# A change to a kernel

A Trainium2 kernel in raw Bass. Each change is traced through the code before it is run; then its result is given, and at the end why.

## The inputs

From the reference program:

~~~python
kernel_name = 'mk_perceiver_d1_seqx_r2_05b1f0'
~~~

The reference program's inputs, by name, type and shape:

~~~text
x: float32 [32, 32, 512]
ctx_1024: float32 [32, 257, 512]
mask_1x1xSxS2_ik0: int32 [1, 1, 32, 257]
L0_xattn_W_q: float32 [512, 512]
L0_xattn_b_q: float32 [512]
L0_xattn_W_k: float32 [512, 512]
L0_xattn_b_k: float32 [512]
L0_xattn_W_v: float32 [512, 512]
L0_xattn_b_v: float32 [512]
L0_xattn_W_o: float32 [512, 512]
L0_xattn_b_o: float32 [512]
L0_attn_Wq: float32 [512, 512]
L0_attn_Wk: float32 [512, 512]
L0_attn_Wv: float32 [512, 512]
L0_attn_Wg: float32 [512, 512]
L0_attn_bg: float32 [512]
L0_attn_Wo: float32 [512, 512]
L0_attn_bo: float32 [512]
L0_attn_ln_gamma: float32 [512]
L0_attn_ln_beta: float32 [512]
L0_ffn_W1: float32 [2048, 512]
L0_ffn_b1: float32 [2048]
L0_ffn_W2: float32 [512, 2048]
L0_ffn_b2: float32 [512]
~~~

## The kernel

This version passes the check below. Parts that the changes do not touch are left out, as marked.

~~~python
from contextlib import ExitStack
import numpy as np
import concourse.bass as bass
from concourse import mybir
ALU = mybir.AluOpType
ACT = mybir.ActivationFunctionType
AX_X = mybir.AxisListType.X
F32 = mybir.dt.float32
F32R = mybir.dt.float32r
BF16 = mybir.dt.bfloat16
I32 = mybir.dt.int32
RADD = bass.bass_isa.ReduceOp.add
P = 128
# ... lines 14 to 19 left out
T = B * S // P
SPT = P // S
FF = 2048
FC = FF // P
# ... lines 24 to 30 left out
def build_block(nc, x, ctx_t, last_t, mask, ident, decay,
                w_xq, w_xk, w_xv, w_xo, w_q, w_k, w_v, w_g, w_o, w_1, w_2,
                b_xq, b_xk, b_xv, b_xo, b_g, b_o, gamma, beta, b_1, b_2, last_values, out):
    with ExitStack() as stack:
# ... lines 35 to 39 left out
        def sem(name):
            return stack.enter_context(nc.semaphore(name))
        K = 1024
        X = sb("X", [T, D], F32, 0)
        w1q = sb("w1q", [C, FF], BF16, 16 * K)
        w2q = sb("w2q", [FC, D], BF16, 32 * K)
# ... lines 46 to 71 left out
        R = U + 80 * K
        END = 229344 - BASE
        wk, wv = pair("wk", [C, D], U), pair("wv", [C, D], U + 16 * K)
        qT = [sb(f"qT{half}", [C, 512], F32, U + (32 + 16 * half) * K) for half in range(2)]
        OT = sb("OT", [C, B * S], F32, U + 64 * K)
        row_xo = sb("row_xo", [D], F32, U + 64 * K)
        xT = [pair(f"xT{half}", [C, 512], R + 16 * K * half) for half in range(2)]
# ... lines 79 to 105 left out
        row_b1 = sb("row_b1", [FF], F32, U)
# ... lines 107 to 116 left out
        h_sb, hq = sb("h_sb", [FF], F32, R + 48 * K), sb("hq", [FF], BF16, R + 56 * K)
        hqT = sb("hqT", [FC, P], BF16, R + 60 * K)
        yq, yqT = sb("yq", [D], BF16, R + 74 * K), sb("yqT", [C, P], BF16, R + 75 * K)
        assert R + 76 * K <= END
        bank = [stack.enter_context(nc.psum_tensor(f"bank{i}", [P, 512], F32)) for i in range(8)]
        bank_b = {i: bank[i][:, :].bitcast(BF16) for i in (0, 5, 6)}
        x_landed, ident_landed, small_landed = (
            [sem(f"x{k}_landed") for k in range(T // 2)], sem("ident_landed"), sem("small_landed"))
        stage_landed = [sem("stage0_landed"), sem("stage1_landed")]
        weights_high, weights_low = sem("weights_high"), sem("weights_low")
        placed_landed = {"v": sem("v_landed"), "g": sem("g_landed")}
        placed_high, placed_low, b1_landed = sem("placed_high"), sem("placed_low"), sem("b1_landed")
        inputs_set, exponents_set, residual_biased = sem("inputs_set"), sem("exponents_set"), sem("residual_biased")
        x_stats, x_moments, x_veps, x_rstd = sem("x_stats"), sem("x_moments"), sem("x_veps"), sem("x_rstd")
        x_scaled, x_turned, xT_high, xT_low = sem("x_scaled"), sem("x_turned"), sem("xT_high"), sem("xT_low")
        last_projected, last_kept, last_stored = sem("last_projected"), sem("last_kept"), sem("last_stored")
        q_projected, q_kept = sem("q_projected"), sem("q_kept")
        context_landed, context_high, context_split = sem("context_landed"), sem("context_high"), sem("context_split")
        last_landed, queries_picked = [sem("last0_landed"), sem("last1_landed")], sem("queries_picked")
        keys_projected, keys_kept = sem("keys_projected"), sem("keys_kept")
        values_projected, values_kept = sem("values_projected"), sem("values_kept")
        scores_ready, scores_masked, exps_ready = sem("scores_ready"), sem("scores_masked"), sem("exps_ready")
        sums_inverted, mixed_summed = sem("sums_inverted"), sem("mixed_summed")
        probs_turned, probs_kept = sem("probs_turned"), sem("probs_kept")
        last_weighed, mixed, mixed_kept = sem("last_weighed"), sem("mixed"), sem("mixed_kept")
        mixed_turned, OT_kept = sem("mixed_turned"), sem("OT_kept")
        ffn_landed = [sem("ffn0_landed"), sem("ffn1_landed")]
        ffn_summed, ffn_step, ffn_scaled = sem("ffn_summed"), sem("ffn_step"), sem("ffn_scaled")
        o_high, o_low, o_projected, o_added = sem("o_high"), sem("o_low"), sem("o_projected"), sem("o_added")
        rows_landed = sem("rows_landed")
        t_stats, t_moments, t_veps, t_rstd = sem("t_stats"), sem("t_moments"), sem("t_veps"), sem("t_rstd")
        t_scaled, t_turned, tT_high, tT_low = sem("t_scaled"), sem("t_turned"), sem("tT_high"), sem("tT_low")
        t_projected, qkv_kept = sem("t_projected"), sem("qkv_kept")
        gates_biased, tanh_ready, gates_ready = sem("gates_biased"), sem("tanh_ready"), sem("gates_ready")
        qk_turned, tqT_kept, tkT_kept = sem("qk_turned"), sem("tqT_kept"), sem("tkT_kept")
        s_ready, s_decayed, retained = sem("s_ready"), sem("s_decayed"), sem("retained")
        rT_kept, r_turned = sem("rT_kept"), sem("r_turned")
        r_stats, r_moments, r_veps, r_rstd = sem("r_stats"), sem("r_moments"), sem("r_veps"), sem("r_rstd")
        r_scaled, r_shifted, r_gated = sem("r_scaled"), sem("r_shifted"), sem("r_gated")
        g_turned, gT_high, gT_low = sem("g_turned"), sem("gT_high"), sem("gT_low")
        r_projected, r_added, t_rebiased = sem("r_projected"), sem("r_added"), sem("t_rebiased")
        y_stats, y_moments, y_veps, y_rstd = sem("y_stats"), sem("y_moments"), sem("y_veps"), sem("y_rstd")
        y_scaled, y_step, y_rounded, y_ready = sem("y_scaled"), sem("y_step"), sem("y_rounded"), sem("y_ready")
        y_turned, yT_kept = sem("y_turned"), sem("yT_kept")
# ... lines 161 to 167 stand in the diff
        def later(n):
            return not isinstance(n, int) or n >= 1
        def hold(dve, place, signal, value):
            dve.wait_ge(signal, value)
            dve.memset(carrier[:, place:place + 1], 0.0)
        def chunked(w):
            return w.rearrange("(c p) n -> p c n", p=P)
        def product(pe, to, left, right):
            for c in range(C):
                for i, j in ((0, 0), (0, 1), (1, 0)):
                    last = pe.matmul(to, left(i, c), right(j, c), start=(c == 0 and i + j == 0),
                                     stop=(c == C - 1 and i == 1))
            return last
        staged_weights = [(w_xq, wxq), (w_xk, wk), (w_xv, wv), (w_xo, wxo)] + [
            (w, wt[n]) for w, n in ((w_q, "q"), (w_k, "k"), (w_o, "o"))]
        small = [(bxq[:, :], b_xq), (bxk[:, :], b_xk), (bxv[:, :], b_xv),
                 (lastT[:, :, :], last_t.rearrange("c p b -> p c b")),
                 (row_xo[:, :], b_xo.unsqueeze(0).broadcast_to([P, D]))]
        small += [(mask_i[S * j:S * (j + 1), :], mask) for j in range(HG)]
        tail_rows = [(dec[:, :, :, :], decay)]
        tail_rows += [(r[:, :], v.unsqueeze(0).broadcast_to([P, D])) for r, v in (
            (row_gamma, gamma), (row_beta, beta), (row_bg, b_g), (row_bo, b_o), (row_b2, b_2))]
        def staged_ready(eng, n):
            eng.wait_ge(stage_landed[n % 2], 16 * (n // 2 + 1))
        O_BANK = (0, 1, 7)
# ... lines 193 to 198 stand in the diff
                if n >= 2:
                    sp.wait_ge(weights_low, n - 1)
                    if n == 4:
                        sp.wait_ge(last_projected, 1)
                sp.dma_start(stage[n % 2][:, :, :], chunked(staged_weights[n][0])).then_inc(stage_landed[n % 2], 16)
            def load_tokens(k):
                part = slice(2 * k, 2 * k + 2)
                sp.dma_start(X[:, part, :], x.rearrange("(t p) d -> p t d", p=P)[:, part, :]).then_inc(x_landed[k], 16)
            load_tokens(0)
            load_tokens(1)
            load_weight(0)
            load_tokens(2)
            load_tokens(3)
            load_weight(1)
            load_weight(2)
            sp.wait_ge(inputs_set, 2)
            sp.dma_start(raw[:, :, 0:KEYS], ctx_t[:, :, 0, :].rearrange("c p k -> p c k")).then_inc(context_landed, 16)
            sp.wait_ge(last_kept, 2 * C - 1)
            sp.dma_start(last_values, vlast[0:B, :].rearrange("b (j w) -> b j w", j=HG)).then_inc(last_stored, 16)
            sp.wait_ge(last_stored, 16)
            def load_last(b, par):
                sp.dma_start(v_last[par][:, :, :],
                             last_values[bass.ds(b, 1), :, :].rearrange("b j w -> (b j) w").unsqueeze(1).broadcast_to(
                                 [HG, S, C * DH])).then_inc(last_landed[par], 16)
            load_last(0, 0)
            def load(b, par):
                sp.wait_ge(context_split, b)
                sp.dma_start(raw[:, :, 0:KEYS],
                             ctx_t[:, :, bass.ds(b, 1), :].rearrange("c p b k -> p c (b k)")).then_inc(context_landed, 16)
                if later(b - 1):
                    sp.wait_ge(last_weighed, b - 1)
                load_last(b, par)
            load(1, 1)
            with sp.Fori(1, B // 2) as i:
                load(2 * i, 0)
                load(2 * i + 1, 1)
            sp.wait_ge(ffn_step, 24)
            load_weight(3)
            load_weight(4)
            sp.wait_ge(queries_picked, B)
            for w, n in ((w_v, "v"), (w_g, "g")):
                sp.dma_start(placed[n][:, :, :], chunked(w)).then_inc(placed_landed[n], 16)
            load_weight(5)
            load_weight(6)
            sp.wait_ge(OT_kept, B)
            for dst, src in tail_rows:
# ... lines 245 to 253 stand in the diff
            def turn_x(t):
                pe.wait_ge(x_scaled, t + 1)
                if t >= 2:
                    pe.wait_ge(xT_low, t - 1)
                for c in range(C):
                    last = pe.transpose(bank[t % 2][:, c * P:(c + 1) * P], xn[:, t % 2, c * P:(c + 1) * P], idf[:, :])
                last.then_inc(x_turned, 1)
            def project_queries(n):
                half, g = n // C, n % C
                if g == 0:
                    pe.wait_ge(xT_low, (half + 1) * C)
                if n >= C:
                    pe.wait_ge(q_kept, n - C + 1)
                product(pe, bank[4 + n % 4][:, :], lambda i, c: wxq[i][:, c, g * P:(g + 1) * P],
                        lambda j, c: xT[half][j][:, c, :]).then_inc(q_projected, 1)
            pe.wait_ge(ident_landed, 16)
            for t in range(C):
                turn_x(t)
            pe.wait_ge(weights_low, 1)
            for k in range(2):
                project_queries(k)
                turn_x(4 + 2 * k)
                turn_x(5 + 2 * k)
            project_queries(2)
            project_queries(3)
            pe.wait_ge(small_landed, 16 * len(small))
            project_queries(4)
            project_queries(5)
            staged_ready(pe, 2)
            for c in range(C):
                last = pe.matmul(bank[3][0:B, :], lastT[:, c, :], stage[0][:, c, :], start=(c == 0), stop=(c == C - 1))
            last.then_inc(last_projected, 1)
            project_queries(6)
            project_queries(7)
            pe.wait_ge(weights_low, 3)
            def project_keys(b, par):
                pe.wait_ge(context_split, b + 1)
                for m in range(C):
                    if m == 0 and later(b):
                        pe.wait_ge(keys_kept, 4 * b)
                    if m in (1, 2) and later(b):
                        pe.wait_ge(values_kept, 2 * b - 2 + m)
                    if m == 3:
# ... lines 297 to 299 left out
            def project_values(b, par, half):
                pe.wait_ge(keys_kept, 4 * b + 2 + half)
                product(pe, bank[1 + half][:, :], lambda i, c: ctxs[par][i][:, c, half * P:(half + 1) * P],
# ... lines 303 to 313 left out
            def turn(b):
                pe.wait_ge(exps_ready, 4 * b + 4)
                for half in range(2):
                    for g in range(C):
                        last = pe.transpose(bank[4 + half][:, g * P:(g + 1) * P],
                                            probs[:, g, half * P:(half + 1) * P], idf[:, :])
                    last.then_inc(probs_turned, 1)
            def mix(b, par):
                pe.wait_ge(probs_kept, 2 * b + 2)
                pe.wait_ge(values_kept, 2 * b + 2)
                if later(b):
                    pe.wait_ge(OT_kept, b)
                for g in range(C):
                    for half in range(2):
                        for j in range(HG):
                            h = HG * g + (j - g) % HG
                            last = pe.matmul(bank[3][DH * j:DH * (j + 1), g * DH:(g + 1) * DH],
                                             pT[:, half, g, j * S:(j + 1) * S], vals[:, par, half, h * DH:(h + 1) * DH],
                                             start=(half == 0), stop=(half == 1))
# ... lines 333 to 336 left out
            def sequence(b, par):
                project_keys(b, par)
                if later(b - 1):
                    turn_mixed(b - 2)
                project_values(b, par, 0)
                if later(b):
# ... lines 343 to 345 left out
                if later(b):
# ... lines 347 to 350 left out
            with pe.Fori(1, B // 2) as i:
# ... lines 352 to 358 left out
                        lambda j, c: wxo[j][:, c, :]).then_inc(o_projected, 1)
            turn_mixed(B - 2)
            pe.wait_ge(weights_low, 4)
            pe.wait_ge(values_kept, 2 * B)
            project_output(0)
            project_output(1)
            turn(B - 1)
            project_output(2)
            mix(B - 1, 1)
            project_output(3)
            turn_mixed(B - 1)
            project_output(4)
            project_output(5)
            def turn_tokens(t):
                pe.wait_ge(t_scaled, t + 1)
                if later(t):
                    pe.wait_ge(gates_biased, t)
                for c in range(C):
                    last = pe.transpose(bank[2][:, c * P:(c + 1) * P], tn[:, c * P:(c + 1) * P], idf[:, :])
                last.then_inc(t_turned, 1)
            def project_tokens(t, n, ffn=True):
                if isinstance(t, int) and t == 0:
                    pe.wait_ge(*((weights_low, 5), (weights_low, 6), (placed_low, 1), (placed_low, 2))[n])
                    if n < 2:
                        pe.wait_ge(o_added, T - 1 + n)
                if n == 0:
                    pe.wait_ge(tT_low, t + 1)
                    if ffn:
                        pe.wait_ge(yT_kept, t - 1)
                if n == 1 and later(t):
                    pe.wait_ge(s_decayed, 4 * t)
                if n == 2 and ffn:
                    pe.wait_ge(h_biased, 4 * (t - 2) + 3)
                if n == 3 and later(t):
                    pe.wait_ge(gT_low, t)
                product(pe, bank[QKVG_BANK[n]][:, :], lambda i, c: tT[i][:, c, :],
                        lambda j, c: wt["qkvg"[n]][j][:, c, :]).then_inc(t_projected, 1)
            def turn_queries_keys(t):
                for n, source in enumerate((q_sb, k_sb)):
                    pe.wait_ge(qkv_kept, 3 * t + 1 + n)
                    for c in range(C):
                        last = pe.transpose(bank[n][:, c * P:(c + 1) * P], source[:, c * P:(c + 1) * P], idf[:, :])
                    last.then_inc(qk_turned, 1)
            def retention_scores(t, down, more):
# ... lines 403 to 410 stand in the diff
                        last = pe.matmul(bank[S_BANK[j]][:, g * P:(g + 1) * P], tkT[rows, g, :], tqT[rows, g, :],
                                         start=True, stop=True)
                        if g == C - 1:
                            last.then_inc(s_ready, 1)
            def retain(t):
                if later(t):
                    pe.wait_ge(r_added, t)
                pe.wait_ge(s_decayed, 4 * t + 4)
                for g in range(C):
                    for j in range(HG):
                        h = HG * g + j
                        last = pe.matmul(bank[4][DH * j:DH * (j + 1), g * P:(g + 1) * P],
                                         v_sb[:, h * DH:(h + 1) * DH], s_sb[:, j, g, :], start=True, stop=True)
                last.then_inc(retained, 1)
            def turn_retained(t, fed):
                if later(fed):
                    pe.wait_ge(ffn_biased, fed)
                pe.wait_ge(rT_kept, t + 1)
                for c in range(C):
                    last = pe.transpose(bank[7][:, c * P:(c + 1) * P], rT_sb[:, c, :], idf[:, :])
                last.then_inc(r_turned, 1)
            def turn_gated(t):
                pe.wait_ge(r_gated, t + 1)
                for c in range(C):
                    last = pe.transpose(bank[2][:, c * P:(c + 1) * P], r_sb[:, c * P:(c + 1) * P], idf[:, :])
                last.then_inc(g_turned, 1)
            def project_gated(t, to, ffn=True):
                pe.wait_ge(gT_low, t + 1)
                if isinstance(t, int) and t == 0:
                    pe.wait_ge(weights_low, 7)
                if ffn:
                    pe.wait_ge(h_biased, 4 * t)
                product(pe, bank[to][:, :], lambda i, c: gT[i][:, c, :],
                        lambda j, c: wt["o"][j][:, c, :]).then_inc(r_projected, 1)
            def turn_quantised(t):
                pe.wait_ge(y_ready, t + 1)
                for c in range(C):
                    last = pe.transpose(bank_b[0][:, c * P:(c + 1) * P], yq[:, c * P:(c + 1) * P], idb[:, :])
                last.then_inc(y_turned, 1)
            def feed_up(t, quarters):
                pe.wait_ge(yT_kept, t + 1)
                for n in quarters:
                    for c in range(C):
                        last = pe.matmul(bank[UP_BANK[n]][:, :], yqT[:, c, :], w1q[:, c, n * 512:(n + 1) * 512],
                                         start=(c == 0), stop=(c == C - 1))
                    last.then_inc(hidden, 1)
            def turn_hidden(t):
                for half in range(2):
                    pe.wait_ge(h_ready, 2 * t + 1 + half)
                    for c in range(FC // 2):
                        f = half * FC // 2 + c
                        last = pe.transpose(bank_b[5 + half][:, c * P:(c + 1) * P], hq[:, f * P:(f + 1) * P], idb[:, :])
                    last.then_inc(h_turned, 1)
# ... lines 464 to 470 stand in the diff
            def tail(t, back=True, down=True, more=True):
                project_tokens(t, 0, down)
                project_tokens(t, 1, down)
                if back:
                    turn_gated(t - 1)
                project_tokens(t, 2, down)
# ... lines 477 to 484 stand in the diff
                    feed_down(t - 2)
                if more:
                    turn_tokens(t + 1)
                if back:
                    turn_quantised(t - 1)
                retain(t)
                if back:
                    feed_up(t - 1, (0, 1))
                turn_retained(t, 0 if not down else t - 1 if more else t - 2)
                if back:
                    feed_up(t - 1, (2, 3))
            turn_tokens(0)
            project_output(T - 2)
            pe.wait_ge(OT_kept, B)
            project_output(T - 1)
            tail(0, back=False, down=False)
            tail(1, down=False)
            with pe.Fori(2, T - 1) as t:
                tail(t)
            tail(T - 1, more=False)
            pe.wait_ge(h_biased, 4 * (T - 2) + 2)
            turn_hidden(T - 3)
            pe.wait_ge(r_scaled, T)
            feed_down(T - 3, range(FC // 2))
            turn_gated(T - 1)
            feed_down(T - 3, range(FC // 2, FC))
            project_gated(T - 1, 1, False)
            turn_hidden(T - 2)
            feed_down(T - 2, range(FC // 2), 2)
            turn_quantised(T - 1)
            feed_down(T - 2, range(FC // 2, 3 * FC // 4), 2)
            pe.wait_ge(h_biased, 4 * (T - 1))
            feed_up(T - 1, range(4))
            feed_down(T - 2, range(3 * FC // 4, FC), 2)
            turn_hidden(T - 1)
            pe.wait_ge(ffn_biased, T - 2)
            feed_down(T - 1)
        @block.scalar
        def _(act):
            act.dma_start(idf[:, :], ident).then_inc(ident_landed, 16)
            for dst, src in small:
                act.dma_start(dst, src).then_inc(small_landed, 16)
            def split_weight(n):
# ... lines 528 to 533 left out
            def keep_queries(n):
                half, g = n // C, n % C
                act.wait_ge(q_projected, n + 1)
                act.activation(qT[half][:, g, :], bank[4 + n % 4][:, :], ACT.Identity,
# ... lines 538 to 570 left out
            def keep_values(b, par, half):
                act.wait_ge(values_projected, 2 * b + half + 1)
                act.activation(vals[:, par, half, :], bank[1 + half][:, :], ACT.Copy).then_inc(values_kept, 1)
            def keep_turned(b):
                for half in range(2):
                    act.wait_ge(probs_turned, 2 * b + half + 1)
                    act.activation(pT[:, half, :, :], bank[4 + half][:, :].rearrange("p (g n) -> p g n", g=C), ACT.Copy).then_inc(probs_kept, 1)
            def sequence(b, par):
                if later(b):
# ... lines 580 to 582 left out
                if later(b):
# ... lines 584 to 588 left out
                if later(b):
# ... lines 590 to 598 left out
            with act.Fori(1, C + 1) as i:
# ... lines 600 to 603 left out
            with act.Fori(C + 1, B // 2 - 1) as i:
# ... lines 605 to 607 left out
            act.wait_ge(queries_picked, B)
            split_weight(3)
            sequence(B - 1, 1)
            def tokens_high(t):
                act.wait_ge(t_turned, t + 1)
                act.activation(tT[0][:, :, :], bank[2][:, :].rearrange("p (c n) -> p c n", c=C), ACT.Copy).then_inc(tT_high, 1)
            def output_high(k):
                part = slice(256 * k, 256 * k + 256)
                if k == T // 2 - 1:
                    act.wait_ge(OT_kept, B)
                act.activation(oT[0][:, :, part], OT[:, :, part], ACT.Copy).then_inc(o_high, 1)
            def split_placed(n):
                act.wait_ge(placed_landed[n], 16)
                act.activation(wt[n][0][:, :, :], placed[n][:, :, :], ACT.Copy).then_inc(placed_high, 1)
            act.wait_ge(keys_projected, C * B)
            act.wait_ge(OT_kept, B - 4)
            output_high(0)
            for g in range(C):
                exponentiate(B - 1, g)
            output_high(1)
            output_high(2)
            keep_turned(B - 1)
            act.wait_ge(values_projected, 2 * B)
            split_weight(4)
            output_high(3)
            split_placed("v")
            tokens_high(0)
            act.wait_ge(o_low, T // 2)
            split_weight(5)
            act.wait_ge(mixed, B)
            split_placed("g")
            def keep_projected(t, n):
                act.wait_ge(t_projected, 4 * t + n + 1)
                act.activation((q_sb, k_sb, v_sb)[n][:, :], bank[QKVG_BANK[n]][:, :], ACT.Copy).then_inc(qkv_kept, 1)
            def keep_queries_keys(t):
                for n, (to, kept) in enumerate(((tqT, tqT_kept), (tkT, tkT_kept))):
                    act.wait_ge(qk_turned, 2 * t + n + 1)
                    act.activation(to[:, :, :], bank[n][:, :].rearrange("p (c n) -> p c n", c=C), ACT.Copy).then_inc(kept, 1)
            def activate_hidden(t, n):
                act.wait_ge(h_biased, 4 * t + n + 1)
                part = h_sb[:, n * 512:(n + 1) * 512]
                act.activation(part, part, ACT.Gelu).then_inc(h_active, 1)
            def gated_high(t):
                act.wait_ge(g_turned, t + 1)
# ... lines 652 to 658 stand in the diff
                act.wait_ge(y_turned, t + 1)
                act.activation(yqT[:, :, :], bank_b[0][:, 0:D].rearrange("p (c n) -> p c n", c=C), ACT.Copy).then_inc(yT_kept, 1)
            def tail(t, back=True, down=True, more=True):
                if down:
                    for n in range(4):
                        activate_hidden(t - 2, n)
                keep_projected(t, 0)
                keep_projected(t, 1)
                if back:
# ... lines 668 to 676 stand in the diff
                    tokens_high(t + 1)
                if back:
                    keep_quantised(t - 1)
                act.wait_ge(retained, t + 1)
                act.activation(rT_sb[:, :, :], bank[4][:, :].rearrange("p (g n) -> p g n", g=C), ACT.Copy).then_inc(rT_kept, 1)
            act.wait_ge(o_projected, T)
            split_weight(6)
            tail(0, back=False, down=False)
            tail(1, down=False)
            with act.Fori(2, T - 1) as t:
                tail(t)
            tail(T - 1, more=False)
            activate_hidden(T - 2, 0)
            activate_hidden(T - 2, 1)
            keep_hidden(T - 3, 0)
            keep_hidden(T - 3, 1)
            activate_hidden(T - 2, 2)
            activate_hidden(T - 2, 3)
            gated_high(T - 1)
            keep_hidden(T - 2, 0)
            keep_hidden(T - 2, 1)
            keep_quantised(T - 1)
            for n in range(4):
                activate_hidden(T - 1, n)
            keep_hidden(T - 1, 0)
            keep_hidden(T - 1, 1)
        @block.gpsimd
        def _(pool):
            pool.memset(minus_half[:, :], -0.5).then_inc(exponents_set, 1)
            pool.memset(minus_one[:, :], -1.0).then_inc(exponents_set, 1)
            pool.memset(eps_ln[:, :], ATT_EPS).then_inc(exponents_set, 1)
            pool.memset(eps_retention[:, :], RET_EPS).then_inc(exponents_set, 1)
            pool.wait_ge(exponents_set, 4)
            def invert_deviation(norm, eps, n, n_moments, moments, veps, rstd, t):
                _, mom, ve, rs = norm
                pool.wait_ge(moments, n_moments)
                pool.tensor_tensor(ve[:, 0:n], mom[:, 0:n, 1], eps[:, 0:n], ALU.add).then_inc(veps, 1)
                pool.wait_ge(veps, t + 1)
                pool.tensor_tensor(rs[:, 0:n], ve[:, 0:n], minus_half[:, 0:n], ALU.pow).then_inc(rstd, 1)
            for k in range(T // 2):
                part = [v[:, 2 * k:2 * k + 2] for v in x_norm]
                invert_deviation(part, eps_ln, 2, 2 * k + 2, x_moments, x_veps, x_rstd, k)
            pool.wait_ge(small_landed, 16 * len(small))
# ... lines 720 to 723 left out
            def pick_queries(b, par, half):
                if later(b - 1):
                    pool.wait_ge(scores_ready, 4 * (b - 1))
                pool.tensor_copy(qs[par][:, :, :],
                                 qT[half][:, :, bass.ds(b * S - 512 * half, S)]).then_inc(queries_picked, 1)
# ... lines 729 to 740 left out
            def scale_weights():
                steps = (
# ... lines 743 to 745 left out
                    lambda: pool.tensor_scalar(w_scale[:, :], w_total[:, :], 1.0 / (FF * D), QUANT_EPS, ALU.mult, ALU.max),
# ... lines 747 to 774 left out
            for n in range(8, 16):
                half = (2 * n - 6) // 16
                pick_queries(2 * n - 6, 0, half)
                quantise_chunk(n, lambda: pick_queries(2 * n - 5, 1, half))
            with pool.Fori(13, B // 2) as i:
# ... lines 780 to 796 left out
            with pool.Fori(1, T - 1) as t:
# ... lines 798 to 802 left out
        def _(dve):
# ... lines 804 to 827 left out
            def split_context(b, par):
                dve.wait_ge(context_landed, 16 * b + 16)
                if later(b - 1):
# ... lines 831 to 870 left out
            def mask_scores(b, g):
                if g == 0 and later(b):
# ... lines 873 to 880 left out
            def weigh_last(b, par, nth):
                dve.wait_ge(last_landed[par], 16 * nth + 16)
                if later(b):
# ... lines 884 to 900 left out
            def sequence(b, par, nth, more=True):
                if later(b):
                    for g in range(C):
                        mask_scores(b - 1, g)
                if later(b):
                    invert_sums(b - 1)
                if later(b - 1):
                    keep_output(b - 2)
                if more:
# ... lines 910 to 912 left out
                if later(b):
# ... lines 914 to 917 left out
            with dve.Fori(1, B // 2 - 1) as i:
# ... lines 919 to 921 left out
            sequence(B - 1, 1, B // 2 - 1, more=False)
# ... lines 923 to 983 left out
                dve.tensor_scalar(scales[:, 1:2], scales[:, 0:1], QUANT_EPS, 1.0 / QB, ALU.max, ALU.mult).then_inc(step, 1)
                dve.wait_ge(step, 4 * n + 2)
                dve.reciprocal(scales[:, 2:3], scales[:, 1:2]).then_inc(step, 1)
                dve.tensor_scalar(scales[:, 3:4], scales[:, 1:2], w_scale[:, weight:weight + 1], None, ALU.mult).then_inc(step, 1)
                dve.wait_ge(step, 4 * n + 4)
            def measure_normed(t):
                moments_of(tile(t), y_norm, y_stats, y_moments, t + 1, 5)
            def quantise_tokens(t):
                dve.wait_ge(y_rstd, t + 1)
                dve.tensor_scalar(y_sb[:, :], tile(t), y_norm[1][:, 0, 0:1], y_norm[3][:, 0:1],
                                  ALU.subtract, ALU.mult).then_inc(y_scaled, 1)
                dve.wait_ge(y_scaled, t + 1)
                dve.tensor_reduce(y_quant[:, 0:1], y_sb[:, :], AX_X, ALU.max, apply_absolute_value=True).then_inc(y_step, 1)
                quantiser(y_quant, y_step, t, 0)
                dve.tensor_scalar(y_sb[:, :], y_sb[:, :], y_quant[:, 2:3], ROUND, ALU.mult, ALU.add).then_inc(y_rounded, 1)
                dve.wait_ge(y_rounded, t + 1)
                dve.tensor_scalar(yq[:, :], y_sb[:, :], ROUND, QB, ALU.subtract, ALU.min).then_inc(y_ready, 1)
            def bias_hidden(t, n):
                part = slice(n * 512, (n + 1) * 512)
                dve.wait_ge(hidden, 4 * t + n + 1)
                dve.scalar_tensor_tensor(out=h_sb[:, part], in0=bank[UP_BANK[n]][:, :], scalar=y_quant[:, 3:4],
                                         in1=row_b1[:, part], op0=ALU.mult, op1=ALU.add).then_inc(h_biased, 1)
            def gate(t):
                dve.wait_ge(t_projected, 4 * t + 4)
                dve.tensor_tensor(z_sb[:, :], bank[QKVG_BANK[3]][:, :], row_bg[:, :], ALU.add).then_inc(gates_biased, 1)
            def finish_gate(t):
                dve.wait_ge(tanh_ready, t + 1)
                dve.scalar_tensor_tensor(out=z_sb[:, :], in0=th_sb[:, :], scalar=1.0, in1=z_sb[:, :],
                                         op0=ALU.add, op1=ALU.mult).then_inc(gates_ready, 1)
            def decay_scores(t):
                for j in range(HG):
                    dve.wait_ge(s_ready, 4 * t + j + 1)
                    dve.tensor_tensor(s_sb[:, j, :, :], bank[S_BANK[j]][:, :].rearrange("p (c n) -> p c n", c=C),
                                      dec[:, j, :, :], ALU.mult).then_inc(s_decayed, 1)
            def measure_part(t, n, parts):
                size = FF // parts
                dve.wait_ge(h_active, 4 * t + (n + 1) * 4 // parts)
                dve.tensor_reduce(h_max[:, n:n + 1], h_sb[:, n * size:(n + 1) * size], AX_X, ALU.max,
                                  apply_absolute_value=True).then_inc(h_measured, 1)
            def scale_hidden(t, parts, measured, scales):
                dve.wait_ge(h_measured, measured)
                dve.tensor_reduce(scales[:, 0:1], h_max[:, 0:parts], AX_X, ALU.max).then_inc(h_step, 1)
                quantiser(scales, h_step, t, 1)
            def quantise_hidden(t, half, scales=h_quant):
# ... lines 1028 to 1033 stand in the diff
                moments_of(bank[7][:, :], r_norm, r_stats, r_moments, t + 1, 6)
                dve.wait_ge(r_moments, t + 1)
                dve.scalar_tensor_tensor(out=r_sb[:, :], in0=bank[7][:, :], scalar=r_norm[1][:, 0, 0:1],
                                         in1=row_gamma[:, :], op0=ALU.subtract, op1=ALU.mult).then_inc(r_scaled, 1)
            def gate_retained(t):
                dve.wait_ge(r_rstd, t + 1)
                dve.wait_ge(r_scaled, t + 1)
                dve.scalar_tensor_tensor(out=r_sb[:, :], in0=r_sb[:, :], scalar=r_norm[3][:, 0:1],
                                         in1=row_beta[:, :], op0=ALU.mult, op1=ALU.add).then_inc(r_shifted, 1)
                dve.wait_ge(r_shifted, t + 1)
                dve.wait_ge(gates_ready, t + 1)
                dve.tensor_tensor(r_sb[:, :], r_sb[:, :], z_sb[:, :], ALU.mult).then_inc(r_gated, 1)
            def add_forward(t, part=h_sb[:, 0:D], scales=h_quant, place=7):
                dve.wait_ge(ffn_projected, t + 1)
                dve.scalar_tensor_tensor(out=part, in0=bank[place][:, :], scalar=scales[:, 3:4],
                                         in1=row_b2[:, :], op0=ALU.mult, op1=ALU.add).then_inc(ffn_biased, 1)
                dve.wait_ge(ffn_biased, t + 1)
                dve.tensor_tensor(tile(t), tile(t), part, ALU.add).then_inc(out_ready, 1)
                dve.wait_ge(out_ready, t + 1)
            def gated_low(t):
                dve.wait_ge(gT_high, t + 1)
                dve.scalar_tensor_tensor(out=gT[1][:, :, :], in0=bank[2][:, :].rearrange("p (c n) -> p c n", c=C),
                                         scalar=0.5, in1=gT[0][:, :, :].bitcast(F32), op0=ALU.mult,
                                         op1=ALU.subtract).then_inc(gT_low, 1)
            def add_retained(t, place):
                dve.wait_ge(r_projected, t + 1)
                dve.wait_ge(t_rebiased, t + 1)
                dve.tensor_tensor(tile(t), tile(t), bank[place][:, :], ALU.add).then_inc(r_added, 1)
                hold(dve, 7, r_added, t + 1)
            def tail(t, back=True, down=True, more=True):
                if back:
                    scale_retained(t - 1)
                if down:
                    bias_hidden(t - 2, 0)
                if back:
                    gate_retained(t - 1)
                if down:
                    for n in range(1, 4):
                        bias_hidden(t - 2, n)
                if down:
                    measure_part(t - 2, 0, 2)
                    measure_part(t - 2, 1, 2)
                    scale_hidden(t - 2, 2, 2 * (t - 2) + 2, h_quant)
                if back:
                    gated_low(t - 1)
                if down:
                    quantise_hidden(t - 2, 0)
                    quantise_hidden(t - 2, 1)
                if more:
                    measure_tokens(t + 1)
                if back:
                    add_retained(t - 1, 4)
                    measure_normed(t - 1)
                if more:
                    scale_tokens(t + 1)
                if back:
                    quantise_tokens(t - 1)
                gate(t)
                decay_scores(t)
                if down and more:
                    add_forward(t - 2)
                finish_gate(t)
                if more:
                    tokens_low(t + 1)
            dve.wait_ge(o_added, T)
            dve.wait_ge(rows_landed, 16 * len(tail_rows))
            tail(0, back=False, down=False)
            dve.wait_ge(b1_landed, 16)
            tail(1, down=False)
            with dve.Fori(2, T - 1) as t:
                tail(t)
            tail(T - 1, more=False)
            dve.wait_ge(h_ready, 2 * (T - 2))
            bias_hidden(T - 2, 0)
            bias_hidden(T - 2, 1)
            scale_retained(T - 1)
            gate_retained(T - 1)
            bias_hidden(T - 2, 2)
            bias_hidden(T - 2, 3)
            measure_part(T - 2, 0, 4)
            measure_part(T - 2, 1, 4)
            gated_low(T - 1)
# ... lines 1116 to 1122 stand in the diff
            quantise_hidden(T - 2, 1, last_quant)
            quantise_tokens(T - 1)
            add_forward(T - 3, part=r_sb[:, :])
            dve.wait_ge(h_ready, 2 * (T - 1))
            for n in range(4):
                bias_hidden(T - 1, n)
            for n in range(4):
                measure_part(T - 1, n, 4)
            scale_hidden(T - 1, 4, 2 * (T - 2) + 8, h_quant)
            quantise_hidden(T - 1, 0)
            quantise_hidden(T - 1, 1)
            add_forward(T - 2, part=r_sb[:, :], scales=last_quant, place=2)
            add_forward(T - 1, part=r_sb[:, :])
def shape_constants():
    ident = np.eye(P, dtype=np.float32)
    gammas = 1.0 - 2.0 ** (-5.0 - np.arange(H, dtype=np.float64))
    s, t = np.meshgrid(np.arange(P), np.arange(P), indexing="ij")
    seen = (s // S == t // S) & (t >= s)
    decay = np.where(seen[None], gammas[:, None, None] ** np.maximum(t - s, 0)[None], 0.0) / np.sqrt(float(DH))
    decay = decay.reshape(C, HG, P, P).transpose(2, 1, 0, 3)
    return ident, np.ascontiguousarray(decay.astype(np.float32))
def layout(inputs):
    f = {n: np.asarray(a) for n, a in inputs.items()}
    ident, decay = shape_constants()
    ctx = f["ctx_1024"]
    def by_place(a):
        heads = a.reshape(C, HG, DH, -1)
        return np.stack([np.stack([heads[g, (p - g) % HG] for g in range(C)]) for p in range(HG)]).reshape(D, -1)
    turned = ctx.transpose(2, 0, 1).reshape(C, P, B, KEYS)
    arrays = {
        "x": f["x"].reshape(B * S, D), "ctx_t": turned, "last_t": turned[:, :, :, KEYS - 1],
        "mask": f["mask_1x1xSxS2_ik0"].reshape(S, KEYS), "ident": ident, "decay": decay,
        "w_xq": f["L0_xattn_W_q"], "w_xk": f["L0_xattn_W_k"], "w_xv": f["L0_xattn_W_v"], "w_xo": by_place(f["L0_xattn_W_o"]),
        "w_q": f["L0_attn_Wq"], "w_k": f["L0_attn_Wk"], "w_v": f["L0_attn_Wv"], "w_g": f["L0_attn_Wg"],
        "w_o": f["L0_attn_Wo"], "w_1": f["L0_ffn_W1"].T, "w_2": f["L0_ffn_W2"].T,
        "b_xq": f["L0_xattn_b_q"].reshape(C, P).T, "b_xk": f["L0_xattn_b_k"].reshape(C, P).T,
        "b_xv": by_place(f["L0_xattn_b_v"]).reshape(C, P).T, "b_xo": f["L0_xattn_b_o"], "b_g": f["L0_attn_bg"],
        "b_o": f["L0_attn_bo"], "gamma": f["L0_attn_ln_gamma"], "beta": f["L0_attn_ln_beta"],
        "b_1": f["L0_ffn_b1"], "b_2": f["L0_ffn_b2"],
    }
    return {n: np.ascontiguousarray(a) for n, a in arrays.items()}
def kernel(**inputs):
    import concourse.bacc as bacc
    from concourse.bass_utils import run_bass_kernel_spmd
# ... lines 1167 to 1175 left out
~~~

## The check

Each version is built for the chip and then run in the instruction-level simulator with its race detector on. The run must end, and the outputs must be finite and agree with the reference within bounds. A version can fail by a data race, a semaphore race, a deadlock, NaN or inf, wrong values, a read of memory that it has not written, or a refusal by the build. The simulator fills memory that was never written with NaN and refuses most reads of bytes that still belong to an earlier tile. The race detector takes semaphore waits and drains, with what follows from them, as order. Queue order serves between TensorE's matmuls and transposes, except in the row-tile case below; on another engine it does not order a compute instruction's write after an earlier compute instruction's read, whatever the distance. It also counts as data races, when nothing orders them, two engines on one PSUM bank and 32-partition quadrant, reads included; two matmuls from different row tiles of one tiling mode into one bank and quadrant; and two Pool instructions in which different Q7 cores both read or both write the same 16 partitions, the cores being counted from each operand's start partition. A wait on an engine's compute instruction covers its earlier compute instructions. Most reads of SBUF or PSUM bytes last written under another tensor's name are refused, padding included.

## Change 1, to the kernel above

~~~diff
--- before.py
+++ after.py
@@ -161,7 +161,7 @@
         hidden, h_biased, h_active = sem("hidden"), sem("h_biased"), sem("h_active")
         h_step, h_rounded, h_ready = sem("h_step"), sem("h_rounded"), sem("h_ready")
         h_measured = sem("h_measured")
-        h_turned, hT_kept = sem("h_turned"), sem("hT_kept")
+        h_turned, hT_kept, hT_landed = sem("h_turned"), sem("hT_kept"), [sem("hT0_landed"), sem("hT1_landed")]
         ffn_projected, ffn_biased, out_ready, stored = (
             sem("ffn_projected"), sem("ffn_biased"), sem("out_ready"), sem("stored"))
         block = stack.enter_context(nc.Block())
@@ -193,6 +193,7 @@
         QKVG_BANK = (0, 1, 3, 2)
         S_BANK = (5, 6, 3, 1)
         UP_BANK = (5, 6, 3, 4)
+        TURNED = T - 3
         @block.sync
         def _(sp):
             def load_weight(n):
@@ -245,9 +246,22 @@
                 sp.dma_start(dst, src).then_inc(rows_landed, 16)
             sp.wait_ge(o_projected, T)
             sp.dma_start(row_b1[:, :], b_1.unsqueeze(0).broadcast_to([P, FF])).then_inc(b1_landed, 16)
-            with sp.Fori(0, T) as t:
+            def turn_hidden(t):
+                if later(t):
+                    sp.wait_ge(ffn_projected, t)
+                for half in range(2):
+                    sp.wait_ge(h_ready, 2 * t + 1 + half)
+                    sp.dma_start_transpose(hqT[:, half * FC // 2:(half + 1) * FC // 2, :],
+                                           hq[:, half * FF // 2:(half + 1) * FF // 2]).then_inc(hT_landed[half], 16)
+            def store(t):
                 sp.wait_ge(out_ready, t + 1)
                 sp.dma_start(out[bass.ds(t * P, P), :], X[:, bass.ds(t, 1), :].rearrange("p t d -> p (t d)")).then_inc(stored, 16)
+            for t in range(TURNED):
+                turn_hidden(t)
+                if t:
+                    store(t - 1)
+            with sp.Fori(TURNED - 1, T) as t:
+                store(t)
             sp.wait_ge(stored, 16 * T)
         @block.tensor
         def _(pe):
@@ -403,8 +417,6 @@
                 pe.wait_ge(tqT_kept, t + 1)
                 pe.wait_ge(tkT_kept, t + 1)
                 pe.wait_ge(qkv_kept, 3 * t + 3)
-                if down and more:
-                    pe.wait_ge(hT_kept, 2 * (t - 2) + 2)
                 for g in range(C):
                     for j in range(HG):
                         rows = slice(DH * j, DH * (j + 1))
@@ -464,7 +476,10 @@
             def feed_down(t, chunks=range(FC), to=7):
                 for f in chunks:
                     if f % (FC // 2) == 0:
-                        pe.wait_ge(hT_kept, 2 * t + 1 + f // (FC // 2))
+                        if isinstance(t, int) and t >= TURNED:
+                            pe.wait_ge(hT_kept, 2 * (t - TURNED) + 1 + f // (FC // 2))
+                        else:
+                            pe.wait_ge(hT_landed[f // (FC // 2)], 16 * t + 16)
                     last = pe.matmul(bank[to][:, :], hqT[:, f, :], w2q[:, f, :], start=(f == 0), stop=(f == FC - 1))
                 if chunks[-1] == FC - 1:
                     last.then_inc(ffn_projected, 1)
@@ -477,8 +492,6 @@
                 if back:
                     project_gated(t - 1, 4, down)
                 turn_queries_keys(t)
-                if down and more:
-                    turn_hidden(t - 2)
                 project_tokens(t, 3, down)
                 retention_scores(t, down, more)
                 if down and more:
@@ -652,7 +665,7 @@
                 act.activation(gT[0][:, :, :], bank[2][:, :].rearrange("p (c n) -> p c n", c=C), ACT.Copy,
                                scale=0.5).then_inc(gT_high, 1)
             def keep_hidden(t, half):
-                act.wait_ge(h_turned, 2 * t + half + 1)
+                act.wait_ge(h_turned, 2 * (t - TURNED) + half + 1)
                 act.activation(hqT[:, half * FC // 2:(half + 1) * FC // 2, :],
                                bank_b[5 + half][:, :].rearrange("p (c n) -> p c n", n=P), ACT.Copy).then_inc(hT_kept, 1)
             def keep_quantised(t):
@@ -668,9 +681,6 @@
                     gated_high(t - 1)
                 keep_projected(t, 2)
                 keep_queries_keys(t)
-                if down and more:
-                    keep_hidden(t - 2, 0)
-                    keep_hidden(t - 2, 1)
                 act.wait_ge(gates_biased, t + 1)
                 act.activation(th_sb[:, :], z_sb[:, :], ACT.Tanh, scale=0.5).then_inc(tanh_ready, 1)
                 if more:
@@ -1028,6 +1038,9 @@
                 part = slice(half * FF // 2, (half + 1) * FF // 2)
                 dve.tensor_scalar(h_sb[:, part], h_sb[:, part], scales[:, 2:3], ROUND, ALU.mult, ALU.add).then_inc(h_rounded, 1)
                 dve.wait_ge(h_rounded, 2 * t + half + 1)
+                if half == 0 and later(t) and not (isinstance(t, int) and t > TURNED):
+                    dve.wait_ge(hT_landed[0], 16 * t)
+                    dve.wait_ge(hT_landed[1], 16 * t)
                 dve.tensor_scalar(hq[:, part], h_sb[:, part], ROUND, QB, ALU.subtract, ALU.min).then_inc(h_ready, 1)
             def scale_retained(t):
                 dve.wait_ge(r_turned, t + 1)
@@ -1116,7 +1129,7 @@
             measure_part(T - 2, 2, 4)
             measure_part(T - 2, 3, 4)
             scale_hidden(T - 2, 4, 2 * (T - 2) + 4, last_quant)
-            dve.wait_ge(h_turned, 2 * (T - 2))
+            dve.wait_ge(h_turned, 2)
             quantise_hidden(T - 2, 0, last_quant)
             add_retained(T - 1, 1)
             measure_normed(T - 1)
~~~

### Trace

1. Hunks, in order.
- Semaphores: adds `hT_landed`, a list of two.
- `TURNED = T - 3`.
- `sp`: a new `turn_hidden(t)` issues DMA transposes `hq` to `hqT` by halves; stores are split between a Python loop and a `Fori`.
- `pe`: `retention_scores` loses its `hT_kept` wait (banks 5, 6, 3, 1). `feed_down` waits on `hT_kept` or `hT_landed`. `tail` loses `turn_hidden(t - 2)` (banks 5, 6).
- `act`: `keep_hidden` counts from `TURNED`; two calls leave `tail`.
- `dve`: `quantise_hidden` gains waits on both `hT_landed`; the late `h_turned` wait becomes 2.

2. Sizes. `qT` has two halves of 512 columns, so B*S = 1024 and T = 8. D = 512, C = 4, FC = 16, and TURNED = 5. Tails with `down and more` are t = 2..6, so they held hidden turns 0..4. `for t in range(TURNED)` on SP covers 0..4. PE keeps turns 5, 6 and 7 after `tail(T - 1, more=False)`. Each token tile is turned exactly once.

3. Does each `feed_down` pick the right semaphore? In `Fori(2, T - 1)` the argument t - 2 is symbolic, so it waits on `hT_landed[f // 8]` at 16*(t-2)+16: 16 for tile 0, 48 for tile 2, 80 for tile 4. SP gives each half 16 per tile, 80 in all. The integer calls are 5, 6, 7: waits on `hT_kept` of 1, 2 then 3, 4 then 5, 6. ACT calls `keep_hidden` for exactly these three tiles, giving 6. Counts agree.

4. `keep_hidden` waits on `h_turned` 2*(t-5)+half+1: 1..6. PE `turn_hidden(5..7)` increments it six times. The DVE line `dve.wait_ge(h_turned, 2)` precedes `quantise_hidden(6)` and covers both halves of turn 5 reading `hq`. `quantise_hidden(7)` has no direct wait, but `bias_hidden(7, n)` waits on `hidden` from `feed_up(T - 1)`, issued on PE after `turn_hidden(T - 2)`; matmuls complete in program order, so the `hq` read is over.

5. Can DVE overwrite `hq` while a DMA reads it? For tile t, half 0 waits on both landed semaphores at 16*t. Tile 0 waits on 0 and passes. Tile 2 waits on 32, tiles 0 and 1 landed. The last tail runs tile 5 as an integer; `t > TURNED` is false, so it waits on 80, which is reached. Tiles 6 and 7 skip it, and step 4 covers those. Half 1 follows the same waits. Closed.

6. Can the DMA overwrite `hqT` while PE reads it? `sp.wait_ge(ffn_projected, t)` means `feed_down(t - 1)` has finished. Before tile 0 no matmul reads it. The region at R + 60K had earlier owners; SP waits on `h_ready` 1, which follows the DVE waits on `h_active` (ACT), `hidden` (PE) and `r_rstd` (Pool), so earlier accesses are behind it as far as the printed lines show. Afterwards ACT writes `hqT` for tile 5 after `h_turned`, which PE increments after `feed_down(4)`; that matmul itself waited for landing 80. Both the read and the DMA write are ordered.

7. Is one semaphore shared by two DMAs in flight? The Trainium skill's DMA page warns that a later DMA's engine increments can fill an earlier count. Here the next DMA on `hT_landed[half]` is issued only after `ffn_projected` for the previous tile, which PE gives after seeing the full count of both halves. The halves have separate semaphores. At most one DMA per semaphore is in flight.

8. Removed wait in `retention_scores`: it guarded banks 5 and 6 against ACT's reading of hidden turns. Those turns are gone from the loop. The other readers of these banks are `bias_hidden(t - 2)`. `project_gated(t - 1, 4, down)` waits on `h_biased` 4*(t-1) earlier in the same tail, so all four quarters are read. Bank 3 is kept by `qkv_kept` 3t+3 and bank 1 by `tkT_kept`. The score matmuls of different row tiles go to different banks. For t = 2: `h_biased` 4, tile 0 complete. In tail 7 the old wait did not exist.

9. Waits lost on ACT by removing `keep_hidden`: `h_turned` ordered later ACT writes. `th_sb` is ordered by `gates_biased` (DVE, after `finish_gate(t - 1)`), `tT[0]` by `t_turned`, `yqT` by `y_turned`, `rT_sb` by `retained`. None leaned on the removed wait.

10. Does `add_forward(t - 2)` writing `h_sb[:, 0:D]` still follow the DVE reads of `h_sb`? It waits on `ffn_projected`, which follows `hT_landed`, whose DMAs were issued after SP waited on `h_ready` 2t+1 and 2t+2. Order holds. Bank 7: `feed_down(t - 2)` follows `gT_low` t, given by DVE after `scale_retained(t - 1)`.

11. Deadlock: SP order is turn 0, turn 1, store 0, turn 2, store 1, turn 3, and so on. Turn 2 needs `ffn_projected` 2 and `h_ready` 5; store 0 needs `out_ready` 1, from `add_forward(0)` in DVE tail 2. DVE's own wait on the landing of tile 1 is in tail 4, for tile 2; turn 1 sits before store 0. PE in tail 4 waits for turn 2, preceded by store 0, which tail 2 already allowed. No cycle. Stores: 0..3, then `Fori(4, 8)`, eight in all, so `stored` reaches 128.

12. Legality of the transpose. SP is HWDGE, dtype is bf16, partitions are 128, the destination is SBUF, the halves' offsets inside `hq` and `hqT` are multiples of 2 KiB, no accumulation. All transposes are issued from SP, so no second transposing stream. The input is [128, 1024] and the output is [128, 8, 128]; `w2q` chunk f needs column f*128+p at partition p. Whether the builder maps the 3-D output as `(c p) n -> p c n` the Trainium skill does not say; it is the natural reading of a transposed [1024, 128] block, and `hT` from PE has the same layout. This stays an open risk of refusal or wrong values.

13. Weighing. No ordering or counting fault was found. The riskiest new access is the DMA transpose reading `hq` and writing `hqT`; `dve.wait_ge(hT_landed[...], 16 * t)` and `sp.wait_ge(ffn_projected, t)` close its two sides. The remaining doubt is the builder's handling of the transpose shape. The forecast is that it passes.

Verdict before the run: it passes the check (chance of passing: 73 in 100).

### Result

The version passed the check. It also gave the right result on a Trainium2 chip.

## Why change 1 passed

A near version failed with a semaphore race:

~~~text
SemaphoreRace: PE (I-1606) waits for semaphore $216 hT_landed >= 16, which can be met by SP (I-252) (incremented it to 16) and also by SP (I-254) (incremented it to 32): on hardware the wait may pass after either.
~~~

From that version to this one:

~~~diff
--- before.py
+++ after.py
@@ -162,5 +162,5 @@
         h_step, h_rounded, h_ready = sem("h_step"), sem("h_rounded"), sem("h_ready")
         h_measured = sem("h_measured")
-        h_turned, hT_kept, hT_landed = sem("h_turned"), sem("hT_kept"), sem("hT_landed")
+        h_turned, hT_kept, hT_landed = sem("h_turned"), sem("hT_kept"), [sem("hT0_landed"), sem("hT1_landed")]
         ffn_projected, ffn_biased, out_ready, stored = (
             sem("ffn_projected"), sem("ffn_biased"), sem("out_ready"), sem("stored"))
@@ -253,12 +253,12 @@
                     sp.wait_ge(h_ready, 2 * t + 1 + half)
                     sp.dma_start_transpose(hqT[:, half * FC // 2:(half + 1) * FC // 2, :],
-                                           hq[:, half * FF // 2:(half + 1) * FF // 2]).then_inc(hT_landed, 16)
+                                           hq[:, half * FF // 2:(half + 1) * FF // 2]).then_inc(hT_landed[half], 16)
             def store(t):
                 sp.wait_ge(out_ready, t + 1)
                 sp.dma_start(out[bass.ds(t * P, P), :], X[:, bass.ds(t, 1), :].rearrange("p t d -> p (t d)")).then_inc(stored, 16)
-            turn_hidden(0)
-            with sp.Fori(1, TURNED) as t:
+            for t in range(TURNED):
                 turn_hidden(t)
-                store(t - 1)
+                if t:
+                    store(t - 1)
             with sp.Fori(TURNED - 1, T) as t:
                 store(t)
@@ -480,5 +480,5 @@
                             pe.wait_ge(hT_kept, 2 * (t - TURNED) + 1 + f // (FC // 2))
                         else:
-                            pe.wait_ge(hT_landed, 32 * t + 16 + 16 * (f // (FC // 2)))
+                            pe.wait_ge(hT_landed[f // (FC // 2)], 16 * t + 16)
                     last = pe.matmul(bank[to][:, :], hqT[:, f, :], w2q[:, f, :], start=(f == 0), stop=(f == FC - 1))
                 if chunks[-1] == FC - 1:
@@ -1040,5 +1040,6 @@
                 dve.wait_ge(h_rounded, 2 * t + half + 1)
                 if half == 0 and later(t) and not (isinstance(t, int) and t > TURNED):
-                    dve.wait_ge(hT_landed, 32 * t)
+                    dve.wait_ge(hT_landed[0], 16 * t)
+                    dve.wait_ge(hT_landed[1], 16 * t)
                 dve.tensor_scalar(hq[:, part], h_sb[:, part], ROUND, QB, ALU.subtract, ALU.min).then_inc(h_ready, 1)
             def scale_retained(t):
~~~

The weakest place is two transposes of one tile in flight together. SP issues half 0 on `h_ready` 2t+1 and half 1 on 2t+2, and nothing makes it wait for half 0 to land, while `feed_down` begins after half 0 alone.

In the near version both did `.then_inc(hT_landed, 16)` and PE waited on `32 * t + 16 + 16 * (f // (FC // 2))`. That is 16 for tile 0's first half. The message shows the two increments, I-252 to 16 and I-254 to 32, that can meet this wait in I-1606. The Trainium skill's DMA page gives the rule: a DMA posts its 16 in parts from engines that finish independently, so with two in flight on one semaphore, a count of 16 may mix both and half 0 may still be stale.

Here `.then_inc(hT_landed[half], 16)` and `pe.wait_ge(hT_landed[f // (FC // 2)], 16 * t + 16)` give each half its own count. Between tiles, `sp.wait_ge(ffn_projected, t)` keeps the next transpose on the same semaphore back until PE has seen both halves of the previous tile. So one DMA per semaphore is in flight. `hq` is protected by the two DVE waits on `16 * t`. The SP loop also changed from `Fori` to a Python `range`; its effect alone was not run.

The trace in hindsight. The forecast was right. Step 7 decided it: separate semaphores for the halves, and `ffn_projected` between tiles. One sentence of step 8 is false: `bias_hidden(t - 2)` is not the only other reader of banks 5 and 6, because `decay_scores` reads them too, through `S_BANK`. Its reads of tile t - 1 are covered by `pe.wait_ge(s_decayed, 4 * t)` in `project_tokens(t, 1, down)`, earlier in the same tail, so the step's conclusion stands. Recounted: T = 8, TURNED = 5, DMA turns 0 to 4, 80 per half semaphore, `hT_kept` up to 6, `stored` 128, DVE waits 32 for tile 2 and 80 for tile 5. Step 8's `h_biased` 4*(t-1) does cover every quarter of tile t-2.

Step 12 left open whether the builder accepts the [128, 8, 128] output in the `c p` order; the passing check and the correct chip result settle it for this shape. Step 6 rested partly on left-out lines for the earlier owners of the `hqT` region; the race detector found nothing there.

To carry over. When PE transposes are replaced by DMA transposes issued in halves, check each wait for a partial count: every DMA increment of that semaphore that the wait does not count must be ordered after the wait or after the increments that it counts.
